# Vector-engine instruction streams: variance buffer preset in the layer norms, order of the last key group's rotary steps, and the per-trip step counts

A Trainium2 kernel in raw Bass, reviewed for correctness before it was run.

## The reference

~~~python
import numpy as np
import jax
import jax.numpy as jnp
def _softmax(x, axis=-1):
    return jax.nn.softmax(x, axis=axis)
def _gelu(x):
    return jax.nn.gelu(x, approximate=True)
def _silu(x):
    return jax.nn.silu(x)
def _sigmoid(x):
    return jax.nn.sigmoid(x)
def _layernorm(x, axis=-1, eps=1e-05):
    m = jnp.mean(x, axis=axis, keepdims=True)
    v = jnp.var(x, axis=axis, keepdims=True)
    return (x - m) / jnp.sqrt(v + eps)
def _scatter_add(tgt, idx, src, axis=0):
    return tgt.at[idx].add(src)
def _segment_sum(src, seg, n):
    return jax.ops.segment_sum(src, seg, n)
kernel_name = 'mk_xattn_ffn_d2_seqx_r8_f4271e'
def setup_inputs(seed: int=0):
    np.random.seed(seed)
    _w = jnp.asarray
    def _rec_inputs():
        import jax
        import jax.numpy as jnp
        _rk = jax.random.key(seed)
        x = 7.22e-05 + 1 * jax.random.normal(jax.random.fold_in(_rk, 1), (32, 128, 128), jnp.float32)
        _lenS = 128 - jax.random.randint(jax.random.fold_in(_rk, 7), (32,), 0, max(1, 128 // 4) + 1, jnp.int32)
        _lenS2 = 77 - jax.random.randint(jax.random.fold_in(_rk, 8), (32,), 0, max(1, 77 // 4) + 1, jnp.int32)
        _ctx_1024P = jax.random.normal(jax.random.fold_in(_rk, 11), (32, 16, 128), jnp.float32)
        _ctx_1024c = jax.random.dirichlet(jax.random.fold_in(_rk, 511), 0.3 * jnp.ones((16,), jnp.float32), (32, 77))
        _ctx_1024t = jnp.einsum('bsk,bkd->bsd', _ctx_1024c, _ctx_1024P)
        _ctx_1024t = _ctx_1024t * jax.lax.rsqrt(jnp.mean(jnp.square(_ctx_1024t)) + 1e-12) * 0.953939
        ctx_1024 = 4.13588e-05 + 0.999923 * (_ctx_1024t + 0.3 * jax.random.normal(jax.random.fold_in(_rk, 611), (32, 77, 128), jnp.float32))
        _validS = jnp.arange(128)[None, :] < _lenS[:, None]
        _validS2 = jnp.arange(77)[None, :] < _lenS2[:, None]
        _causal = jnp.tril(jnp.ones((128, 128), dtype=bool))
        mask_BxSxS2_ik0 = jnp.where(jnp.broadcast_to(_validS2[:, None, :], (32, 128, 77)), 0, 1).astype(jnp.int32)
        mask_1x1xSxS2_ik0 = jnp.where(jnp.broadcast_to(_validS2[0:1, None, None, :], (1, 1, 128, 77)), 0, 1).astype(jnp.int32)
        return (x, ctx_1024, mask_BxSxS2_ik0, mask_1x1xSxS2_ik0)
    x, ctx_1024, mask_BxSxS2_ik0, mask_1x1xSxS2_ik0 = _rec_inputs()
    def _L0_xattn_setup():
        import jax, jax.numpy as jnp
        import numpy as np
        INF = 1000000000.0
        N_HEAD, QK_DIM, V_DIM, D_MODEL = (16, 64, 64, 128)
        B, S = (4, 256)
        def rope(x):
            b, s, h, d = x.shape
            inv_freq = 1.0 / 10000.0 ** (jnp.arange(0, d, 2, dtype=jnp.float32) / d)
            ang = jnp.arange(s, dtype=jnp.float32)[:, None] * inv_freq
            cos = jnp.cos(ang)[None, :, None, :]
            sin = jnp.sin(ang)[None, :, None, :]
            x1, x2 = (x[..., 0::2], x[..., 1::2])
            out_even = x1 * cos - x2 * sin
            out_odd = x1 * sin + x2 * cos
            return jnp.stack([out_even, out_odd], axis=-1).reshape(x.shape)
        key = jax.random.key(seed)
        ks = jax.random.split(key, 8)
        q = jax.random.normal(ks[0], (B, S, D_MODEL), dtype=jnp.float32)
        k = jax.random.normal(ks[1], (B, S, D_MODEL), dtype=jnp.float32)
        v = jax.random.normal(ks[2], (B, S, D_MODEL), dtype=jnp.float32)
        sd = 1.0 / np.sqrt(D_MODEL)
        Wq = jax.random.normal(ks[3], (D_MODEL, N_HEAD * QK_DIM), dtype=jnp.float32) * sd
        Wk = jax.random.normal(ks[4], (D_MODEL, N_HEAD * QK_DIM), dtype=jnp.float32) * sd
        Wv = jax.random.normal(ks[5], (D_MODEL, N_HEAD * V_DIM), dtype=jnp.float32) * sd
        Wo = jax.random.normal(ks[6], (N_HEAD * V_DIM, D_MODEL), dtype=jnp.float32) * (1.0 / np.sqrt(N_HEAD * V_DIM))
        mask = jnp.broadcast_to(jnp.tril(jnp.ones((S, S), dtype=jnp.int32)), (B, S, S))
        return {'q': q, 'k': k, 'v': v, 'Wq': Wq, 'Wk': Wk, 'Wv': Wv, 'Wo': Wo, 'mask': mask}
    _L0_xattn_all = _L0_xattn_setup()
    _L0_xattn_in = {k: v for k, v in _L0_xattn_all.items() if k in ('Wq', 'Wk', 'Wv', 'Wo')}
    del _L0_xattn_all
    def _L0_ffn_setup():
        import jax, jax.numpy as jnp
        import numpy as np
        INT4_QMAX = 7.0
        def simulate_quantize_int4(w):
            scale = jnp.max(jnp.abs(w)) / INT4_QMAX
            q = jnp.clip(jnp.round(w / scale), -8.0, 7.0)
            return q * scale
        key = jax.random.key(seed)
        k_x, k_w, k_bias, k_a, k_b = jax.random.split(key, 5)
        d_in, features, rank = (128, 128, 16)
        x = jax.random.normal(k_x, (4, 1024, d_in), dtype=jnp.float32)
        kernel = jax.random.normal(k_w, (d_in, features), dtype=jnp.float32)
        bias = jax.random.normal(k_bias, (features,), dtype=jnp.float32)
        a = jax.random.normal(k_a, (d_in, rank), dtype=jnp.float32) * (1.0 / np.sqrt(d_in))
        b = jax.random.normal(k_b, (rank, features), dtype=jnp.float32) * 0.01
        return {'x': x, 'kernel': kernel, 'bias': bias, 'a': a, 'b': b}
    _L0_ffn_all = _L0_ffn_setup()
    _L0_ffn_in = {k: v for k, v in _L0_ffn_all.items() if k in ('kernel', 'bias', 'a', 'b')}
    del _L0_ffn_all
    def _L1_xattn_setup():
        import jax, jax.numpy as jnp
        import numpy as np
        B, T, D, H = (2, 256, 128, 16)
        DK = D // H
        key = jax.random.key(seed)
        ks = jax.random.split(key, 12)
        s = 1.0 / np.sqrt(D)
        inp = {'Q': jax.random.normal(ks[0], (B, T, D), jnp.float32), 'K': jax.random.normal(ks[1], (B, T, D), jnp.float32), 'V': jax.random.normal(ks[2], (B, T, D), jnp.float32), 'mask': jnp.tril(jnp.ones((T, T), jnp.int32))[None, None], 'Wq_w': jax.random.normal(ks[3], (D, D), jnp.float32) * s, 'Wq_b': jax.random.normal(ks[4], (D,), jnp.float32) * s, 'Wk_w': jax.random.normal(ks[5], (D, D), jnp.float32) * s, 'Wk_b': jax.random.normal(ks[6], (D,), jnp.float32) * s, 'Wv_w': jax.random.normal(ks[7], (D, D), jnp.float32) * s, 'Wv_b': jax.random.normal(ks[8], (D,), jnp.float32) * s, 'Wo_w': jax.random.normal(ks[9], (D, D), jnp.float32) * s, 'Wo_b': jax.random.normal(ks[10], (D,), jnp.float32) * s}
        return inp
    _L1_xattn_all = _L1_xattn_setup()
    _L1_xattn_in = {k: v for k, v in _L1_xattn_all.items() if k in ('Wq_w', 'Wq_b', 'Wk_w', 'Wk_b', 'Wv_w', 'Wv_b', 'Wo_w', 'Wo_b')}
    del _L1_xattn_all
    def _L1_ffn_setup():
        import jax, jax.numpy as jnp
        import numpy as np
        HIDDEN = 128
        INNER = 512
        def _weight_quant(w):
            scale = 1.0 / jnp.clip(jnp.mean(jnp.abs(w)), 1e-05)
            wq = jnp.clip(jnp.round(w * scale), -1.0, 1.0) / scale
            return w + jax.lax.stop_gradient(wq - w)
        def _act_quant(x):
            scale = 127.0 / jnp.clip(jnp.max(jnp.abs(x), axis=-1, keepdims=True), 1e-05)
            xq = jnp.clip(jnp.round(x * scale), -128.0, 127.0) / scale
            return x + jax.lax.stop_gradient(xq - x)
        def _bitlinear(x, w):
            return jnp.einsum('bsi,oi->bso', _act_quant(x), _weight_quant(w))
        key = jax.random.key(seed)
        k0, k1, k2, k3 = jax.random.split(key, 4)
        x = jax.random.normal(k0, (4, 256, HIDDEN), dtype=jnp.float32)
        w_gate = jax.random.normal(k1, (INNER, HIDDEN), dtype=jnp.float32) / np.sqrt(HIDDEN)
        w_up = jax.random.normal(k2, (INNER, HIDDEN), dtype=jnp.float32) / np.sqrt(HIDDEN)
        w_down = jax.random.normal(k3, (HIDDEN, INNER), dtype=jnp.float32) / np.sqrt(INNER)
        return {'x': x, 'w_gate': w_gate, 'w_up': w_up, 'w_down': w_down}
    _L1_ffn_all = _L1_ffn_setup()
    _L1_ffn_in = {k: v for k, v in _L1_ffn_all.items() if k in ('w_gate', 'w_up', 'w_down')}
    del _L1_ffn_all
    return {'x': x, 'ctx_1024': ctx_1024, 'mask_BxSxS2_ik0': mask_BxSxS2_ik0, 'mask_1x1xSxS2_ik0': mask_1x1xSxS2_ik0, 'L0_xattn_Wq': _L0_xattn_in['Wq'], 'L0_xattn_Wk': _L0_xattn_in['Wk'], 'L0_xattn_Wv': _L0_xattn_in['Wv'], 'L0_xattn_Wo': _L0_xattn_in['Wo'], 'L0_ffn_kernel': _L0_ffn_in['kernel'], 'L0_ffn_bias': _L0_ffn_in['bias'], 'L0_ffn_a': _L0_ffn_in['a'], 'L0_ffn_b': _L0_ffn_in['b'], 'L1_xattn_Wq_w': _L1_xattn_in['Wq_w'], 'L1_xattn_Wq_b': _L1_xattn_in['Wq_b'], 'L1_xattn_Wk_w': _L1_xattn_in['Wk_w'], 'L1_xattn_Wk_b': _L1_xattn_in['Wk_b'], 'L1_xattn_Wv_w': _L1_xattn_in['Wv_w'], 'L1_xattn_Wv_b': _L1_xattn_in['Wv_b'], 'L1_xattn_Wo_w': _L1_xattn_in['Wo_w'], 'L1_xattn_Wo_b': _L1_xattn_in['Wo_b'], 'L1_ffn_w_gate': _L1_ffn_in['w_gate'], 'L1_ffn_w_up': _L1_ffn_in['w_up'], 'L1_ffn_w_down': _L1_ffn_in['w_down']}
def reference(x, ctx_1024, mask_BxSxS2_ik0, mask_1x1xSxS2_ik0, L0_xattn_Wq, L0_xattn_Wk, L0_xattn_Wv, L0_xattn_Wo, L0_ffn_kernel, L0_ffn_bias, L0_ffn_a, L0_ffn_b, L1_xattn_Wq_w, L1_xattn_Wq_b, L1_xattn_Wk_w, L1_xattn_Wk_b, L1_xattn_Wv_w, L1_xattn_Wv_b, L1_xattn_Wo_w, L1_xattn_Wo_b, L1_ffn_w_gate, L1_ffn_w_up, L1_ffn_w_down):
    import jax
    import jax.numpy as jnp
    def _L0_xattn_ref(q, k, v, Wq, Wk, Wv, Wo, mask):
        import jax, jax.numpy as jnp
        import numpy as np
        INF = 1000000000.0
        N_HEAD, QK_DIM, V_DIM, D_MODEL = (16, 64, 64, 128)
        B, S = (4, 256)
        def rope(x):
            b, s, h, d = x.shape
            inv_freq = 1.0 / 10000.0 ** (jnp.arange(0, d, 2, dtype=jnp.float32) / d)
            ang = jnp.arange(s, dtype=jnp.float32)[:, None] * inv_freq
            cos = jnp.cos(ang)[None, :, None, :]
            sin = jnp.sin(ang)[None, :, None, :]
            x1, x2 = (x[..., 0::2], x[..., 1::2])
            out_even = x1 * cos - x2 * sin
            out_odd = x1 * sin + x2 * cos
            return jnp.stack([out_even, out_odd], axis=-1).reshape(x.shape)
        b, ql, _ = q.shape
        kl = k.shape[1]
        Q = (q @ Wq).reshape(b, ql, N_HEAD, QK_DIM)
        K = (k @ Wk).reshape(b, kl, N_HEAD, QK_DIM)
        V = (v @ Wv).reshape(b, kl, N_HEAD, V_DIM)
        Q, K = (rope(Q), rope(K))
        scale = QK_DIM ** 0.5
        attn = jnp.einsum('bqhd,bkhd->bhqk', Q / scale, K)
        attn = jnp.where(mask[:, None, :, :] == 0, -INF, attn)
        attn = jax.nn.softmax(attn, axis=-1)
        out = jnp.einsum('bhqk,bkhd->bqhd', attn, V).reshape(b, ql, N_HEAD * V_DIM)
        return out @ Wo
    def _L0_ffn_ref(x, kernel, bias, a, b):
        import jax, jax.numpy as jnp
        import numpy as np
        INT4_QMAX = 7.0
        def simulate_quantize_int4(w):
            scale = jnp.max(jnp.abs(w)) / INT4_QMAX
            q = jnp.clip(jnp.round(w / scale), -8.0, 7.0)
            return q * scale
        w = simulate_quantize_int4(kernel)
        y = jnp.einsum('bsd,df->bsf', x, w) + bias
        lora = jnp.einsum('bsr,rf->bsf', jnp.einsum('bsd,dr->bsr', x, a), b)
        return y + lora
    def _L1_xattn_ref(Q, K, V, mask, Wq_w, Wq_b, Wk_w, Wk_b, Wv_w, Wv_b, Wo_w, Wo_b):
        import jax, jax.numpy as jnp
        import numpy as np
        B, T, D, H = (2, 256, 128, 16)
        DK = D // H
        b, tq, c = Q.shape
        tk = K.shape[1]
        q = (Q @ Wq_w + Wq_b).reshape(b, tq, H, DK).transpose(0, 2, 1, 3)
        k = (K @ Wk_w + Wk_b).reshape(b, tk, H, DK).transpose(0, 2, 1, 3)
        v = (V @ Wv_w + Wv_b).reshape(b, tk, H, DK).transpose(0, 2, 1, 3)
        scores = jnp.einsum('bhqd,bhkd->bhqk', q, k) / jnp.sqrt(jnp.float32(DK))
        scores = jnp.where(mask == 0, jnp.float32(-1000000000.0), scores)
        attn = jax.nn.softmax(scores, axis=-1)
        out = jnp.einsum('bhqk,bhkd->bhqd', attn, v)
        out = out.transpose(0, 2, 1, 3).reshape(b, tq, c)
        return out @ Wo_w + Wo_b
    def _L1_ffn_ref(x, w_gate, w_up, w_down):
        import jax, jax.numpy as jnp
        import numpy as np
        HIDDEN = 128
        INNER = 512
        def _weight_quant(w):
            scale = 1.0 / jnp.clip(jnp.mean(jnp.abs(w)), 1e-05)
            wq = jnp.clip(jnp.round(w * scale), -1.0, 1.0) / scale
            return w + jax.lax.stop_gradient(wq - w)
        def _act_quant(x):
            scale = 127.0 / jnp.clip(jnp.max(jnp.abs(x), axis=-1, keepdims=True), 1e-05)
            xq = jnp.clip(jnp.round(x * scale), -128.0, 127.0) / scale
            return x + jax.lax.stop_gradient(xq - x)
        def _bitlinear(x, w):
            return jnp.einsum('bsi,oi->bso', _act_quant(x), _weight_quant(w))
        gate = jax.nn.silu(_bitlinear(x, w_gate))
        up = _bitlinear(x, w_up)
        return _bitlinear(gate * up, w_down)
    x = x + _L0_xattn_ref(_layernorm(x, axis=-1), ctx_1024, ctx_1024, L0_xattn_Wq, L0_xattn_Wk, L0_xattn_Wv, L0_xattn_Wo, mask_BxSxS2_ik0)
    x = x + _L0_ffn_ref(_layernorm(x, axis=-1), L0_ffn_kernel, L0_ffn_bias, L0_ffn_a, L0_ffn_b)
    x = x + _L1_xattn_ref(_layernorm(x, axis=-1), ctx_1024, ctx_1024, mask_1x1xSxS2_ik0, L1_xattn_Wq_w, L1_xattn_Wq_b, L1_xattn_Wk_w, L1_xattn_Wk_b, L1_xattn_Wv_w, L1_xattn_Wv_b, L1_xattn_Wo_w, L1_xattn_Wo_b)
    x = x + _L1_ffn_ref(_layernorm(x, axis=-1), L1_ffn_w_gate, L1_ffn_w_up, L1_ffn_w_down)
    return x
_drawn_inputs = setup_inputs
def setup_inputs(seed=0):
    import zlib
    import numpy as np
    out = dict(_drawn_inputs(seed))
    spreads = {}
    factors = {'L0_ffn_a': 8.0,
     'L0_ffn_b': 8.0,
     'L1_xattn_Wq_b': 8.0,
     'L1_xattn_Wk_b': 8.0,
     'L1_xattn_Wv_b': 6.63,
     'L1_xattn_Wo_b': 6.578,
     'L1_ffn_w_gate': 4.002,
     'L1_ffn_w_up': 3.674,
     'L1_ffn_w_down': 3.654}
    for name, (base, spread) in spreads.items():
        noise = np.random.default_rng([zlib.crc32(name.encode()), seed]).standard_normal(out[name].shape)
        drawn = base * np.exp(spread * noise) if base else spread * noise
        out[name] = jnp.asarray(drawn.astype(out[name].dtype))
    for name, factor in factors.items():
        out[name] = (out[name] * factor).astype(out[name].dtype)
    return out
~~~

## The kernel before

This version passed the check below.

Parts that the change does not touch are left out, as marked.

~~~python
import math
from contextlib import ExitStack
import numpy as np
import concourse.bass as bass
from concourse import mybir
ALU = mybir.AluOpType
ACT = mybir.ActivationFunctionType
F32 = mybir.dt.float32
BF16 = mybir.dt.bfloat16
F32R = mybir.dt.float32r
I32 = mybir.dt.int32
AX = mybir.AxisListType.X
R_ADD = bass.bass_isa.ReduceOp.add
R_MAX = bass.bass_isa.ReduceOp.max
B, S, D, KL = 32, 128, 128, 77
PAIRS = B // 2
H0, DK0 = 16, 64
H1, DK1 = 16, 8
TILES = H0 * DK0 // 128
FF = 512
EPS = 1e-5
MASKED = -float(2 ** 30)
MAGIC = 1.5 * 2.0 ** 23
CROW = 96
FOLD = CROW + H0
KP = 80
KM, KR = 64, 13
RPAD = 16
# ... lines 29 to 64 left out
class Steps:
# ... lines 66 to 70 left out
    def wait(self):
        self.engine.wait_ge(self.sem, self.base + self.n)
    def link(self, instruction):
        self.did(instruction)
        self.wait()
# ... lines 76 to 81 left out
def later_weights(nc, ctx, t):
    sb = lambda name, shape, dt: ctx.enter_context(nc.sbuf_tensor(name, shape, dt))
# ... lines 84 to 101 left out
    t["later_in"] = ctx.enter_context(nc.semaphore("later_in"))
    t["later_all"] = 16 * len(t["later_loads"])
class FfnWeights:
    def __init__(self, nc, ctx, t):
        sb = lambda name, shape, dt: ctx.enter_context(nc.sbuf_tensor("f0_" + name, shape, dt))
# ... lines 107 to 109 left out
        self.row_max, self.max_turned, self.max_read, self.lora_turned, self.lora_sbuf, self.lora_done, self.ready = (
            ctx.enter_context(nc.semaphore("f0_" + n))
# ... lines 112 to 116 left out
    def quantise(self, dve, steps, lora_bank, max_bank):
        vector, w, step = self.nc.vector, self.t["f0"]["w"], self.step
        dve.wait_ge(self.max_turned, 1)
        steps.link(vector.tensor_reduce(step[:, 0:1], max_bank[:, 0:D], AX, ALU.max))
        steps.link(vector.tensor_scalar(step[:, 1:2], step[:, 0:1], 1.0 / 7.0, None, ALU.mult))
        steps.link(vector.reciprocal(self.inverse[:], step[:, 1:2]))
        steps.link(vector.tensor_scalar(w[:], w[:], self.inverse[:, 0:1], MAGIC, ALU.mult, ALU.add))
        steps.link(vector.tensor_scalar(w[:], w[:], MAGIC, 7.0, ALU.subtract, ALU.min))
        steps.link(vector.tensor_scalar(w[:], w[:], -8.0, step[:, 1:2], ALU.max, ALU.mult))
        dve.wait_ge(self.lora_turned, 1)
        vector.tensor_copy(self.lora_aT[:], lora_bank[0:16, 0:D]).then_inc(self.lora_sbuf, 1)
# ... lines 128 to 140 left out
class Layer1Start:
    def __init__(self, nc, ctx, t):
        sb = lambda name, shape, dt: ctx.enter_context(nc.sbuf_tensor("s1_" + name, shape, dt))
        sem = lambda name: ctx.enter_context(nc.semaphore("s1_" + name))
# ... lines 145 to 148 left out
        self.st6, self.mv = sb("st6", [S, 2, 6], F32), sb("mv", [S, 2, 2], F32)
        self.var, self.rstd = sb("var", [S, 2], F32), sb("rstd", [S, 2], F32)
        self.xhat = sb("xhat", [S, 2, D], F32)
        self.masks_ready, self.stats_ready, self.rstd_ready, self.xhat_ready, self.bias_added, self.turned = (
            sem(n) for n in ("masks_ready", "stats_ready", "rstd_ready", "xhat_ready", "bias_added", "turned"))
    def masks(self, dve, steps):
        vector, am, kept = self.nc.vector, self.am, self.kept
        dve.wait_ge(self.t["later_in"], self.t["later_all"])
        steps.link(vector.memset(am[:], 0.0))
        steps.did(vector.memset(self.ampad[:], MASKED))
        steps.link(vector.tensor_scalar(am[:, 0:KL], self.t["a1"]["mask"][:], 0.0, MASKED, ALU.is_equal, ALU.mult))
        steps.did(vector.tensor_copy(self.ampad[:, 0:KL], am[:, 0:KL]))
        steps.link(vector.tensor_reduce(kept[:], am[:, 0:KL], AX, ALU.max))
        steps.link(vector.tensor_scalar(kept[:], kept[:], -1.0, float(np.float32(1) / np.sqrt(np.float32(DK1))),
                                        ALU.is_ge, ALU.mult))
        vector.tensor_scalar(self.kept_row[:], self.t["ident"][:], 0.0, kept[:, 0:1], ALU.mult, ALU.add).then_inc(
            self.masks_ready, 1)
    def statistics(self, steps, p):
        vector = self.nc.vector
        for j in range(2):
            steps.did(vector.bn_stats(self.st6[:, j, :], self.t["x"][:, 2 * p + j, :]))
        steps.wait()
        for j in range(2):
            steps.did(vector.bn_aggr(self.mv[:, j, :], self.st6[:, j, :]))
        steps.wait()
        vector.tensor_scalar(self.var[:], self.mv[:, :, 1], EPS, None, ALU.add).then_inc(self.stats_ready, 1)
    def deviation(self, pool, p):
        pool.wait_ge(self.stats_ready, p + 1)
        self.nc.gpsimd.tensor_tensor(self.rstd[:], self.var[:], self.t["minus_half"][:, 0:2], ALU.pow).then_inc(
            self.rstd_ready, 1)
    def rows(self, dve, steps, p):
        dve.wait_ge(self.rstd_ready, p + 1)
        dve.wait_ge(self.turned, p)
        for j in range(2):
            last = self.nc.vector.tensor_scalar(self.xhat[:, j, :], self.t["x"][:, 2 * p + j, :], self.mv[:, j, 0:1],
                                                self.rstd[:, j:j + 1], ALU.subtract, ALU.mult)
            if j == 0:
                steps.did(last)
# ... lines 187 to 192 left out
class LastFfnFront:
    G = 4
    def __init__(self, nc, ctx, t):
        sb = lambda name, shape, dt: ctx.enter_context(nc.sbuf_tensor("f1_" + name, shape, dt))
        sem = lambda name: ctx.enter_context(nc.semaphore("f1_" + name))
        G, NC = self.G, FF // 128
# ... lines 199 to 204 left out
        self.st6, self.mv = sb("st6", [S, G, 6], F32), sb("mv", [S, G, 2], F32)
        self.var, self.rstd = sb("var", [S, G], F32), sb("rstd", [S, G, 1], F32)
        self.xhat = sb("xhat", [S, G, D], F32)
        self.x_max, self.x_step, self.x_scale = sb("x_max", [S, G], F32), sb("x_step", [S, G], F32), sb("x_scale", [S, G, 1], F32)
# ... lines 209 to 232 left out
    def weight_steps(self, dve, steps, bank):
        vector = self.nc.vector
        dve.wait_ge(self.w_means, 1)
        steps.link(vector.tensor_reduce(self.w_mean[:], bank[:, 0:3 * D].rearrange("p (n d) -> p n d", d=D), AX, ALU.add))
        steps.link(vector.tensor_scalar(self.w_mean[:], self.w_mean[:], 1.0 / (FF * D), 1e-5, ALU.mult, ALU.max))
        steps.did(vector.tensor_scalar(self.down_step[:], self.w_mean[:, 2:3], 1.0 / 127.0, None, ALU.mult))
        steps.link(vector.reciprocal(self.w_inv[:], self.w_mean[:]))
    def quantise_weight(self, steps, n):
        vector, w = self.nc.vector, self.w_in[n]
        steps.link(vector.tensor_scalar(w[:], w[:], self.w_inv[:, n:n + 1], MAGIC, ALU.mult, ALU.add))
        steps.link(vector.tensor_scalar(w[:], w[:], MAGIC, 1.0, ALU.subtract, ALU.min))
        vector.tensor_scalar(self.w_q[n][:], w[:], -1.0, None, ALU.max).then_inc(self.w_quant, 1)
    def turn_weight(self, pe, n, bank):
        pe.wait_ge(self.w_quant, n + 1)
        pe.wait_ge(self.w_ready, n)
        for c in range(FF // 128):
            last = self.nc.tensor.transpose(bank[:].bitcast(BF16)[:, 128 * c:128 * c + 128], self.w_q[n][:, c, :],
                                            self.t["identb"][:])
        last.then_inc(self.w_turned, 1)
    def copy_weight(self, act, n, bank):
        act.wait_ge(self.w_turned, n + 1)
        self.nc.scalar.copy(self.wT[n][:], bank[:].bitcast(BF16)[:, 0:FF].rearrange("p (c d) -> p c d", d=128)).then_inc(
            self.w_ready, 1)
    def gather(self, steps, g):
        for j in range(self.G):
            steps.did(self.nc.vector.bn_stats(self.st6[:, j, :], self.t["x"][:, self.G * g + j, :]))
    def aggregate(self, steps):
        vector = self.nc.vector
        steps.wait()
        for j in range(self.G):
            steps.did(vector.bn_aggr(self.mv[:, j, :], self.st6[:, j, :]))
    def variances(self, steps):
        vector = self.nc.vector
        steps.wait()
        vector.tensor_scalar(self.var[:], self.mv[:, :, 1], EPS, None, ALU.add).then_inc(self.stats_ready, 1)
    def inverse_deviation(self, pool, steps, g):
        pool.wait_ge(self.stats_ready, g + 1)
        steps.did(self.nc.gpsimd.tensor_tensor(self.rstd[:, :, 0], self.var[:], self.t["minus_half"][:, 0:self.G], ALU.pow))
    def normalised_rows(self, pool, steps, g):
        G, gpsimd, xhat = self.G, self.nc.gpsimd, self.xhat
        steps.wait()
        steps.link(gpsimd.tensor_tensor(xhat[:], self.t["x"][:, bass.ds(G * g, G), :],
                                        self.mv[:, :, 0:1].broadcast_to([S, G, D]), ALU.subtract))
        gpsimd.tensor_tensor(xhat[:], xhat[:], self.rstd[:].broadcast_to([S, G, D]), ALU.mult).then_inc(self.xhat_ready, 1)
    def row_maxima(self, dve, steps, g):
        dve.wait_ge(self.xhat_ready, g + 1)
        steps.did(self.nc.vector.tensor_reduce(self.x_max[:], self.xhat[:], AX, ALU.max, apply_absolute_value=True))
    def row_steps(self, steps, half):
        vector, x_step = self.nc.vector, self.x_step
        steps.wait()
        steps.link(vector.tensor_scalar(x_step[:], self.x_max[:], 1e-5, 1.0 / 127.0, ALU.max, ALU.mult))
        steps.did(vector.tensor_scalar(self.g_step[half][:], x_step[:], self.w_mean[:, 0:1], None, ALU.mult))
        steps.did(vector.tensor_scalar(self.u_step[half][:], x_step[:], self.w_mean[:, 1:2], None, ALU.mult))
        vector.reciprocal(self.x_scale[:, :, 0], x_step[:]).then_inc(self.scale_ready, 1)
    def round_rows(self, pool, steps, g):
        pool.wait_ge(self.x_turned, g)
        pool.wait_ge(self.scale_ready, g + 1)
        steps.link(self.nc.gpsimd.tensor_tensor(self.xt[:], self.xhat[:], self.x_scale[:].broadcast_to([S, self.G, D]),
                                                ALU.mult))
        self.nc.gpsimd.tensor_tensor(self.xt[:], self.xt[:], self.plus_magic[:].broadcast_to([S, self.G, D]),
                                     ALU.add).then_inc(self.xt_ready, 1)
def layer0_attention(nc, ctx, t):
    sb = lambda name, shape, dt: ctx.enter_context(nc.sbuf_tensor("a0_" + name, shape, dt))
    sem = lambda name: ctx.enter_context(nc.semaphore("a0_" + name))
    x = t["x"]
    wq, wk, wv = (sb(n, [128, 1024], F32) for n in ("wq", "wk", "wv"))
    wo = sb("wo", [128, TILES, D], F32)
    rope = sb("rope", [128, 4, S], F32)
    fold_w = sb("fold_w", [FOLD, H0, KL], BF16)
    ctx_in = [sb(f"ctx_in{i}", [KL, 2, D], F32) for i in range(2)]
# ... lines 303 to 308 left out
    ctxT_hi, ctxT_lo = ([sb(f"ctxT_{n}{i}", [D, 2 * KL], F32R) for i in range(2)] for n in ("hi", "lo"))
    k_turned_all, k_straight_all = sb("k_turned", [128, 924], F32), sb("k_straight", [128, 924], F32)
    turned_all, straight_all = sb("turned", [128, 1536], F32), sb("straight", [128, 1536], F32)
    k_turned, k_straight = ([a[:, 462 * i:462 * i + 462] for i in range(2)] for a in (k_turned_all, k_straight_all))
    turned, straight = ([a[:, 512 * i:512 * i + 512] for i in range(3)] for a in (turned_all, straight_all))
    qr = [sb(f"qr{i}", [128, TILES, 2, S], F32) for i in range(2)]
# ... lines 315 to 325 left out
    kept = sb("kept", [S, 2], F32)
    var = sb("var", [S, 2], F32)
    rstd = sb("rstd", [S, 2], F32)
    scale = sb("scale", [S, 2], F32)
    flat = lambda a: a[:].rearrange("p a b c -> p (a b c)")
    t["spent"] = dict(wq=wq, wv=wv, wk=wk, k_turned=k_turned_all, k_straight=k_straight_all, turned=turned_all,
                      straight=straight_all, qr0=flat(qr[0]), kr0=flat(kr[0]), qr1=flat(qr[1]), kr1=flat(kr[1]),
                      out_n=out_n[:].rearrange("p a b -> p (a b)"), oTn=oTn[:].rearrange("p a b -> p (a b)"))
    bank = t["bank"]
    pa, ps, po = bank[0:2], bank[2:5], bank[5:8]
    first_weights_in, weights_in, inputs_in = sem("first_weights_in"), sem("weights_in"), [sem(f"inputs_in{i}") for i in range(2)]
    WEIGHTS = 16 * 4
# ... lines 338 to 348 left out
    X_CHUNKS = 8
    TURN, Q_TASK, K_TASK, V_TASK = (0, -1), ((0, 0), (1, 0), (0, 1), (0, 2)), ((1, 2), (0, 3), (1, 3)), ((1, 1), (0, 4), (1, 4), (1, 5))
    Q_GROUPS = len(Q_TASK)
    K_GROUPS = ((0, 3), (3, 6), (6, 8))
    SM_BANK = (1, 2, 0)
    SM_COUNT = (lambda b: 2 * b, lambda b: 2 * b, lambda b: 4 * b)
    SM_HEADS = ((0, 2, 4, 6, 8, 10), (1, 3, 5, 7, 9, 11), (12, 14, 13, 15))
    SM_ORDER = ((2, 0), (1, 0), (2, 1), (1, 1), (0, 0), (1, 2), (0, 1), (1, 3), (0, 2), (1, 4), (0, 3), (1, 5),
                (0, 4), (2, 2), (0, 5), (2, 3))
    FOLD_COUNT = lambda b: 4 * b + 1
    ST_BANK = (0, 1, 2, 0)
    ST_COUNT = (lambda b: 4 * b + 2, lambda b: 2 * b + 1, lambda b: 2 * b + 1, lambda b: 4 * b + 3)
    ST_HEADS = ((0, 2, 4, 6), (1, 3, 5, 7), (8, 10, 12, 14), (9, 11, 13, 15))
    PROBS_SLOT = {h: 4 * g + i for g in range(4) for i, h in enumerate(ST_HEADS[g])}
    PV_HEADS = (range(0, 6), range(6, 12), range(12, 16))
    PV_GROUPS = ((0, 1), (2, 3), ())
    VW = DK0 + 1
    HALVES = (slice(0, S // 2), slice(S // 2, S))
    def pairs_loop(engine, slot, steps=None, per=0):
        for p in (0, 1):
            slot(2 * p, p, p % 2, 0, True)
# ... lines 370 to 393 left out
    def sync(sp, second):
# ... lines 395 to 397 left out
        load(0, 0)
        for dst, src in ((wq[:], t["Wq0"]), (rope[:], t["c_rope"])):
            sp.dma_start(dst, src).then_inc(first_weights_in, 16)
        for dst, src in ((wk[:], t["Wk0"]), (wv[:], t["Wv0"]), (wo[:], t["Wo0"].rearrange("(t p) n -> p t n", p=128)), (fold_w[:], t["c_fold0"])):
# ... lines 402 to 410 left out
        def load_next(p, P):
# ... lines 412 to 414 left out
            load(p + 2, P)
        pairs_loop(sp, slot)
    def gpsimd(pool, second):
        steps = Steps(pool, pool_step)
# ... lines 419 to 423 left out
        def pre(p):
            pool.wait_ge(stats_ready, p + 1)
            nc.gpsimd.tensor_tensor(rstd[:], var[:], t["minus_half"][:, 0:2], ALU.pow).then_inc(rstd_ready, 1)
        def rope_turn(p, P, k):
            pool.wait_ge(a_free[Q_TASK[k][0]], a_count(p, Q_TASK[k]) + 1)
            tv = turned[k % 3][:].rearrange("p (n s) -> p n s", s=S)
            sv = straight[k % 3][:].rearrange("p (n s) -> p n s", s=S)
            steps.link(nc.gpsimd.tensor_tensor(tv, tv, rope[:, 1:2, :].broadcast_to([128, 4, S]), ALU.mult))
            nc.gpsimd.tensor_tensor(qr[P][:, 2 * k:2 * k + 2, :, :].rearrange("p t j s -> p (t j) s"), sv, tv,
                                    ALU.add).then_inc(roped, 1)
        def rope_keys(p, P, k):
            lo, hi = K_GROUPS[k]
            n = 2 * (hi - lo)
            pool.wait_ge(a_free[K_TASK[k][0]], a_count(p, K_TASK[k]) + 1)
            tv = k_turned[k % 2][:, 0:n * KL].rearrange("p (n s) -> p n s", s=KL)
            steps.link(nc.gpsimd.tensor_tensor(tv, tv, rope[:, 3:4, 0:KL].broadcast_to([128, n, KL]), ALU.mult))
            nc.gpsimd.tensor_tensor(kr[P][:, lo:hi, :, :].rearrange("p t j s -> p (t j s)"), k_straight[k % 2][:, 0:n * KL],
                                    k_turned[k % 2][:, 0:n * KL], ALU.add).then_inc(k_roped, 1)
        pre(0)
        for k in range(Q_GROUPS):
# ... lines 444 to 448 left out
        def slot(b, p, P, j, more):
# ... lines 450 to 456 left out
                    t["start"].deviation(pool, 0)
            elif more:
                for k in range(2):
                    rope_keys(p + 1, 1 - P, k)
        pairs_loop(pool, slot, steps, 12)
    def vector(dve, second):
        steps = Steps(dve, dve_step)
        def masks(p, P):
            dve.wait_ge(inputs_in[P], 32 * (p // 2) + 32 if isinstance(p, int) else (p - P) * 16 + 32)
            steps.link(nc.vector.tensor_scalar(am[P][:, :, 0:KL], mask_in[P][:], 0.0, MASKED, ALU.is_equal, ALU.mult))
            steps.did(nc.vector.tensor_reduce(kept[:], am[P][:, :, 0:KL], AX, ALU.max))
        def statistics(p):
            for j in range(2):
                steps.did(nc.vector.bn_stats(st6[:, j, :], x[:, 2 * p + j, :]))
            steps.wait()
            for j in range(2):
                steps.did(nc.vector.bn_aggr(mv[:, j, :], st6[:, j, :]))
            steps.wait()
            nc.vector.tensor_scalar(var[:], mv[:, :, 1], EPS, None, ALU.add).then_inc(stats_ready, 1)
        def normalised_rows(p):
            steps.wait()
            dve.wait_ge(rstd_ready, p + 1)
            for j in range(2):
                steps.did(nc.vector.tensor_scalar(scale[:, j:j + 1], kept[:, j:j + 1], -1.0, rstd[:, j:j + 1],
                                                  ALU.is_ge, ALU.mult))
            steps.wait()
            for j in range(2):
                last = nc.vector.tensor_scalar(xhat[:, j, :], x[:, 2 * p + j, :], mv[:, j, 0:1], scale[:, j:j + 1],
                                               ALU.subtract, ALU.mult)
                if j == 0:
                    steps.did(last)
            last.then_inc(xhat_ready, 1)
        def split_turned(p, P):
            dve.wait_ge(hi_ready, p + 1)
            nc.vector.tensor_tensor(xT_lo[:], pa[0][:, 0:2 * S], xT_hi[:].bitcast(F32), ALU.subtract).then_inc(a_free[0], 1)
            nc.vector.tensor_tensor(ctxT_lo[P][:], ctxT[:], ctxT_hi[P][:].bitcast(F32), ALU.subtract).then_inc(ctx_ready, 1)
        def rope_queries(p, P, k):
            T = Q_TASK[k]
            bk = T[0]
            dve.wait_ge(a_full[bk], a_count(p, T) + 1)
            dve.wait_ge(roped, Q_GROUPS * p + max(k - 2, 0))
            pv = pa[bk][:]
            steps.did(nc.vector.tensor_tensor(
                straight[k % 3][:].rearrange("p (n s) -> p n s", s=S), pv.rearrange("p (n s) -> p n s", s=S),
                rope[:, 0:1, :].broadcast_to([128, 4, S]), ALU.mult))
            nc.vector.stream_shuffle(turned[k % 3][:], pv,
                                     mask=[lane ^ 1 for lane in range(32)]).then_inc(a_free[bk], 1)
        def rope_keys(p, P, k):
            T, (lo, hi) = K_TASK[k], K_GROUPS[k]
            bk, n = T[0], 2 * (hi - lo)
            dve.wait_ge(a_full[bk], a_count(p, T) + 1)
            dve.wait_ge(k_roped, 2 * p)
            pv = pa[bk][:, 0:n * KL]
            sv = k_straight[k % 2][:, 0:n * KL].rearrange("p (n s) -> p n s", s=KL)
            steps.did(nc.vector.tensor_tensor(sv, pv.rearrange("p (n s) -> p n s", s=KL),
                                              rope[:, 2:3, 0:KL].broadcast_to([128, n, KL]), ALU.mult))
            nc.vector.stream_shuffle(k_turned[k % 2][:, 0:n * KL], pv,
                                     mask=[lane ^ 1 for lane in range(32)]).then_inc(a_free[bk], 1)
        def rope_last_keys(p, P):
            T, (lo, hi) = K_TASK[2], K_GROUPS[2]
            bk, n = T[0], 2 * (hi - lo)
            dve.wait_ge(a_full[bk], a_count(p, T) + 1)
            dve.wait_ge(k_roped, 2 * p + 1)
            pv = pa[bk][:, 0:n * KL]
            view = lambda a: a[:, 0:n * KL].rearrange("p (n s) -> p n s", s=KL)
            steps.did(nc.vector.tensor_tensor(view(k_straight[0]), view(pa[bk]),
                                              rope[:, 2:3, 0:KL].broadcast_to([128, n, KL]), ALU.mult))
            steps.link(nc.vector.tensor_tensor(view(k_turned[0]), view(pa[bk]),
                                               rope[:, 3:4, 0:KL].broadcast_to([128, n, KL]), ALU.mult))
            steps.link(nc.vector.stream_shuffle(pv, k_turned[0][:, 0:n * KL], mask=[lane ^ 1 for lane in range(32)]))
            nc.vector.tensor_tensor(kr[P][:, lo:hi, :, :].rearrange("p t j s -> p (t j s)"), k_straight[0][:, 0:n * KL],
                                    pv, ALU.subtract).then_inc(a_free[bk], 1)
        def maxima(b, P, j):
            for m in range(3):
                bk = SM_BANK[m]
                dve.wait_ge(s_full[bk], SM_COUNT[m](b) + 1)
                n, first = len(SM_HEADS[m]), CROW + SM_HEADS[m][0]
                if m < 2:
                    rows = am[P][:, j, first:first + 2 * n - 1:2]
                else:
                    rows = am[P][:, j, first:first + 4].rearrange("p (i e) -> p e i", e=2)
                nc.vector.tensor_reduce(rows, ps[bk][:, 0:n * KL].rearrange("p (h k) -> p h k", k=KL),
                                        AX, ALU.max).then_inc(s_free[bk], 1)
        def normalise(b):
            dve.wait_ge(values_full, 2 * b + 1)
            pv = t["bank56"][:].rearrange("p (r z) -> p r z", r=2)[:, :, 0:6 * VW].rearrange("p r (h d) -> p r h d", d=VW)
            steps.link(nc.vector.reciprocal(rec[:, 0:12, :].rearrange("p (r h) a -> p r h a", r=2), pv[:, :, :, DK0:]))
            nc.vector.tensor_tensor(out_n[:, 0:12, :].rearrange("p (r h) d -> p r h d", r=2), pv[:, :, :, 0:DK0],
                                    rec[:, 0:12, :].rearrange("p (r h) a -> p r h a", r=2).broadcast_to([S, 2, 6, DK0]),
                                    ALU.mult).then_inc(normalised, 1)
            dve.wait_ge(values_full, 2 * b + 2)
            pv = po[2][:, 0:4 * VW].rearrange("p (h d) -> p h d", d=VW)
            steps.link(nc.vector.reciprocal(rec[:, 12:16, :], pv[:, :, DK0:]))
            nc.vector.tensor_tensor(out_n[:, 12:16, :], pv[:, :, 0:DK0], rec[:, 12:16, :].broadcast_to([S, 4, DK0]),
                                    ALU.mult).then_inc(normalised, 1)
# ... lines 552 to 613 left out
                    t["start"].rows(dve, steps, 0)
                if last_pair(p):
                    next(second)
                if more:
                    rope_last_keys(p + 1, 1 - P)
                residual(b - 1)
                if pair(p, 1):
                    t["ffn_weights"].add_lora(dve, po[1])
                if last_pair(p):
                    next(second)
                normalise(b)
                if more:
                    maxima(b + 1, 1 - P, 0)
                if more_pre(p):
                    split_turned(p + 2, P)
        pairs_loop(dve, slot, steps, 44)
        next(second)
        residual(B - 1)
    def scalar(act, second):
        def transposed(p, P):
            act.wait_ge(a_full[0], a_count(p, TURN) + 1)
            nc.scalar.copy(ctxT[:], pa[0][:, 2 * S:2 * S + 2 * KL])
            nc.scalar.copy(ctxT_hi[P][:], pa[0][:, 2 * S:2 * S + 2 * KL])
            nc.scalar.copy(xT_hi[:], pa[0][:, 0:2 * S]).then_inc(hi_ready, 1)
        def values_in(p, P, v):
            bk = V_TASK[v][0]
            act.wait_ge(a_full[bk], a_count(p, V_TASK[v]) + 1)
            nc.scalar.copy(vs[P][:, v // 2, 8 * (v % 2):8 * (v % 2) + 8, 0:DK0],
                           pa[bk][0:KL, :].rearrange("p (h d) -> p h d", d=DK0)).then_inc(a_free[bk], 1)
        def cast_queries(p, P, k):
            act.wait_ge(roped, Q_GROUPS * p + k + 1)
# ... lines 645 to 910 left out
def layer1_attention(nc, ctx, t):
    sb = lambda name, shape, dt: ctx.enter_context(nc.sbuf_tensor("a1_" + name, shape, dt))
    sem = lambda name: ctx.enter_context(nc.semaphore("a1_" + name))
# ... lines 914 to 955 left out
    SCORES = (ps[0][:], ps[1][:], pr[:, 256:512])
    TURNED, PROJECTED = po[:, 256:256 + S], po[:, 384:384 + D]
    MAXIMA = px[0][:].bitcast(BF16)[0:FOLD, 0:S]
    HALVES = (slice(0, S // 2), slice(S // 2, S))
    BLK, HALF, EIGHTH = (blocks[:, 0:8], blocks[:, 8:10], blocks[:, 10:18])
    FEATURES = (slice(0, D // 2), slice(D // 2, D))
    def pairs_loop(engine, slot, steps=None, per=0):
        for p in (0, 1):
            for j in range(2):
# ... lines 965 to 990 left out
    def sync(sp):
# ... lines 992 to 999 left out
        load(1, 1)
        pairs_loop(sp, slot)
        yield
    def gpsimd(pool):
# ... lines 1004 to 1016 left out
        def deviation(p):
            pool.wait_ge(stats_ready, p + 1)
            nc.gpsimd.tensor_tensor(rstd[:], var[:], t["minus_half"][:, 0:2], ALU.pow).then_inc(rstd_ready, 1)
        def out_bias(p):
            pool.wait_ge(setup, 3)
# ... lines 1022 to 1051 left out
        def slot(b, p, P, j, more):
# ... lines 1053 to 1064 left out
                front.magic(pool)
                front.inverse_deviation(pool, steps, 0)
                front.normalised_rows(pool, steps, 0)
            if j == 0 and last_pairs(p, 1):
                front.round_rows(pool, steps, 0)
        pairs_loop(pool, slot, steps, 4)
        yield
    def vector(dve):
        steps = Steps(dve, dve_step)
        def statistics(p):
            dve.wait_ge(fold_set, 1)
            dve.wait_ge(f_done, p + 1)
            for j in range(2):
                steps.did(nc.vector.bn_stats(st6[:, j, :], x[:, 2 * p + j, :]))
            steps.wait()
            for j in range(2):
                steps.did(nc.vector.bn_aggr(mv[:, j, :], st6[:, j, :]))
            steps.wait()
            nc.vector.tensor_scalar(var[:], mv[:, :, 1], EPS, None, ALU.add).then_inc(stats_ready, 1)
        def normalised_rows(p):
            dve.wait_ge(rstd_ready, p + 1)
            dve.wait_ge(turned_in, p)
            for j in range(2):
                last = nc.vector.tensor_scalar(xhat[:, j, :], x[:, 2 * p + j, :], mv[:, j, 0:1], rstd[:, j:j + 1],
                                               ALU.subtract, ALU.mult)
                if j == 0:
                    steps.did(last)
            last.then_inc(xhat_ready, 1)
        def queries(p, P):
            dve.wait_ge(k_ready, p + 1)
            nc.vector.scalar_tensor_tensor(q1[P][:], pa[:, 0:2 * S].rearrange("p (j s) -> p j s", s=S), bq[:, 0:1],
                                           kept_all[:], ALU.add, ALU.mult).then_inc(q_ready, 1)
        def maxima(b):
# ... lines 1098 to 1101 left out
            dve.wait_ge(x_full[2], b + 1)
            steps.link(nc.vector.tensor_reduce(max_r[:], pr[:, 0:256].rearrange("p (h k) -> p h k", k=RPAD), AX, ALU.max))
            nc.vector.tensor_tensor(row_max, max_m[:], max_r[:], ALU.max).then_inc(maxima_ready, 1)
        def normalise(b):
            dve.wait_ge(o_full[0], b + 1)
            pv = po[:, 0:H1 * (DK1 + 1)].rearrange("p (h d) -> p h d", d=DK1 + 1)
            steps.link(nc.vector.reciprocal(rec[:], pv[:, :, DK1:]))
            nc.vector.tensor_tensor(out_n[:], pv[:, :, 0:DK1], rec[:].broadcast_to([S, H1, DK1]),
                                    ALU.mult).then_inc(o_free[0], 1)
# ... lines 1111 to 1157 left out
                maxima(b + 1)
            if j == 0 and more:
                queries(p + 1, 1 - P)
            if last_pairs(p, 2):
                if j == 0:
                    front.weight_sums(dve, steps)
                    front.gather(steps, 0)
                    front.aggregate(steps)
                    front.variances(steps)
                else:
                    front.weight_steps(dve, steps, pm)
                    front.quantise_weight(steps, 0)
            if last_pairs(p, 1) and j == 0:
                front.row_maxima(dve, steps, 0)
                front.row_steps(steps, 0)
        pairs_loop(dve, slot, steps, 36)
        normalise(B - 1)
        residual(B - 1)
    def scalar(act):
        def transposed(p, P):
            act.wait_ge(a_turned, p + 1)
            nc.scalar.copy(xT[:], pa[:, 0:2 * S])
            nc.scalar.copy(ctxT[:], pa[:, 2 * S:2 * S + 2 * KL]).then_inc(turned_in, 1)
        def repeat_context(p):
            act.wait_ge(turned_in, p + 1)
            view = ctxT[:].rearrange("p (j a k) -> p j a k", j=2, a=1)
            nc.scalar.copy(ctx2[:], view[:, :, :, 0:KM].broadcast_to([D, 2, 2, KM]))
            nc.scalar.copy(ctx8[:, :, :, 0:KR], view[:, :, :, KM:KL].broadcast_to([D, 2, 8, KR])).then_inc(ctx_repeated, 1)
        def keys_in(p):
            act.wait_ge(qk_full, p + 1)
            act.wait_ge(keys_ready[1], p)
            nc.scalar.activation(k1[:], pa[:, 2 * S:2 * S + 2 * KL].rearrange("p (j k) -> p j k", k=KL), ACT.Identity,
                                 bias=bk[:, 0:1]).then_inc(k_ready, 1)
        def values_in(p):
            act.wait_ge(values_full, p + 1)
            act.wait_ge(vals_ready, 2 * p)
            nc.scalar.copy(vtmp[:].rearrange("p j m d -> p (j m d)"), pa[:]).then_inc(vals_in, 1)
        def cast_queries(p, P):
            act.wait_ge(q_ready, p + 1)
# ... lines 1197 to 1229 left out
        def slot(b, p, P, j, more):
# ... lines 1231 to 1249 left out
            if last_pairs(p, 1):
                front.copy_weight(act, j, pm)
        pairs_loop(act, slot)
        front.copy_weight(act, 2, pm)
        turned_out(B - 1)
    def tensor(pe):
        def transposes(p, P):
# ... lines 1257 to 1259 left out
            for j in range(2):
                nc.tensor.transpose(pa[:, j * S:(j + 1) * S], xhat[:, j, :], t["ident"][:])
            for j in range(2):
                last = nc.tensor.transpose(pa[:, 2 * S + j * KL:2 * S + (j + 1) * KL], ctx_in[P][:, j, :],
                                           t["ident"][0:KL, 0:KL])
            last.then_inc(a_turned, 1)
        def queries_keys(p):
            pe.wait_ge(turned_in, p + 1)
            nc.tensor.matmul(pa[:, 0:2 * S], wq[:], xT[:], start=True, stop=True)
            nc.tensor.matmul(pa[:, 2 * S:2 * S + 2 * KL], wk[:], ctxT[:], start=True, stop=True).then_inc(qk_full, 1)
        def values_rows(p):
            pe.wait_ge(q_ready, p + 1)
# ... lines 1272 to 1328 left out
        def values(b, p, P, j):
# ... lines 1330 to 1333 left out
            N = DK1 + 1
# ... lines 1335 to 1426 left out
def layer1_ffn(nc, ctx, t):
    sb = lambda name, shape, dt: ctx.enter_context(nc.sbuf_tensor("f1_" + name, shape, dt))
    sem = lambda name: ctx.enter_context(nc.semaphore("f1_" + name))
    x, bank = t["x"], t["bank"]
    G = 4
    TURNS, UNITS = B // G, B // 2
    NC = FF // 128
# ... lines 1434 to 1448 left out
    pX, pU, pG, pH, pY = bank[0], (bank[1], bank[4]), bank[2:4], bank[5:7], bank[7]
    def units_loop(engine, slot, steps=None, per=0):
        def turn(g, half):
            for h in range(2):
# ... lines 1453 to 1476 left out
    def gpsimd(pool):
# ... lines 1478 to 1481 left out
        def slot(g, u, h, half):
            if there(g + 2):
# ... lines 1484 to 1486 left out
                else:
                    front.round_rows(pool, steps, g + 2)
        units_loop(pool, slot, steps, 6)
    def vector(dve):
        steps = Steps(dve, dve_step)
# ... lines 1492 to 1523 left out
                front.gather(steps, g + 2)
            if next_unit(u):
                hidden(u + 1, 1 - h, half if h == 0 else 1 - half, 0)
            if rows:
                if h == 0:
                    front.aggregate(steps)
                else:
                    front.row_maxima(dve, steps, g + 2)
            if next_unit(u):
                hidden(u + 1, 1 - h, half if h == 0 else 1 - half, 1)
            if rows:
                if h == 0:
                    front.variances(steps)
                else:
                    front.row_steps(steps, half)
        units_loop(dve, slot, steps, 36)
        dve.wait_ge(y_full, 2 * UNITS)
        for e in range(2):
            residual(UNITS - 1, 1, e)
    def scalar(act):
        act.wait_ge(front.magic_set, 2)
        def rows_in(g):
            act.wait_ge(x_turned, g + 1)
            nc.scalar.activation(xqT[:], pX[:].rearrange("p (j s) -> p j s", s=S), ACT.Identity,
                                 bias=minus_magic[:, 0:1]).then_inc(xqT_ready, 1)
        def gate(u, h, half):
            for e in range(2):
                if not (isinstance(u, int) and u == 0):
                    act.wait_ge(h_free, 2 * (u - 1) + e + 1)
                act.wait_ge(gate_full, 2 * u + e + 1)
                nc.scalar.activation(silu[:, e, :], pG[e][:], ACT.Silu,
# ... lines 1555 to 1567 left out
        def slot(g, u, h, half):
# ... lines 1569 to 1573 left out
            hidden_in(u)
        units_loop(act, slot)
    def tensor(pe):
        pe.wait_ge(front.w_ready, 3)
# ... lines 1578 to 1613 left out
        def slot(g, u, h, half):
# ... lines 1615 to 1622 left out
            turn_hidden(u)
        units_loop(pe, slot)
        down(UNITS - 1, 1)
    return dict(sync=sync, gpsimd=gpsimd, vector=vector, scalar=scalar, tensor=tensor)
def build(nc, t):
    with ExitStack() as top:
        sb = lambda name, shape, dt: top.enter_context(nc.sbuf_tensor(name, shape, dt))
# ... lines 1630 to 1633 left out
        single = [top.enter_context(nc.psum_tensor(f"bank{i}", [128, 512], F32)) for i in range(5)]
        t["bank56"] = top.enter_context(nc.psum_tensor("bank56", [128, 1024], F32))
        single.append(top.enter_context(nc.psum_tensor("bank7", [128, 512], F32)))
        t["bank"] = [*single[0:5], t["bank56"][:, 0:512], t["bank56"][:, 512:1024], single[5]]
        t["ids_in"] = top.enter_context(nc.semaphore("ids_in"))
        t["x_out"] = top.enter_context(nc.semaphore("x_out"))
# ... lines 1640 to 1666 left out
INPUTS = {
# ... lines 1668 to 1674 left out
def kernel(**inputs):
# ... lines 1676 to 1680 left out
    for name, a in {**named, **constants()}.items():
        arrays["in_" + name] = a
        t[name] = nc.dram_tensor("in_" + name, a.shape, mybir.dt.from_np(a.dtype), kind="ExternalInput").ap()
    for name in ("c_idb", "c_fold0", "c_fold1"):
        t[name] = t[name].bitcast(BF16)
    t["out"] = nc.dram_tensor("out", (B, S, D), F32, kind="ExternalOutput").ap()
# ... lines 1687 to 1689 left out
~~~

## The change

Each layer-norm statistics block now presets its small variance buffer to EPS before aggregation, counted on the Vector engine's own step semaphore. The last key group of the layer 0 rotary embedding issues the sine product first and the cosine product second, so that the cosine product fills the time before the lane shuffle. The per-trip step totals handed to the loops are raised to match the added instructions.

~~~diff
--- before.py
+++ after.py
@@ -167,8 +167,9 @@
         vector = self.nc.vector
         for j in range(2):
             steps.did(vector.bn_stats(self.st6[:, j, :], self.t["x"][:, 2 * p + j, :]))
         steps.wait()
+        steps.did(vector.memset(self.var[:], EPS))
         for j in range(2):
             steps.did(vector.bn_aggr(self.mv[:, j, :], self.st6[:, j, :]))
         steps.wait()
         vector.tensor_scalar(self.var[:], self.mv[:, :, 1], EPS, None, ALU.add).then_inc(self.stats_ready, 1)
@@ -258,8 +259,9 @@
             steps.did(self.nc.vector.bn_stats(self.st6[:, j, :], self.t["x"][:, self.G * g + j, :]))
     def aggregate(self, steps):
         vector = self.nc.vector
         steps.wait()
+        steps.did(vector.memset(self.var[:], EPS))
         for j in range(self.G):
             steps.did(vector.bn_aggr(self.mv[:, j, :], self.st6[:, j, :]))
     def variances(self, steps):
         vector = self.nc.vector
@@ -468,8 +470,9 @@
         def statistics(p):
             for j in range(2):
                 steps.did(nc.vector.bn_stats(st6[:, j, :], x[:, 2 * p + j, :]))
             steps.wait()
+            steps.did(nc.vector.memset(var[:], EPS))
             for j in range(2):
                 steps.did(nc.vector.bn_aggr(mv[:, j, :], st6[:, j, :]))
             steps.wait()
             nc.vector.tensor_scalar(var[:], mv[:, :, 1], EPS, None, ALU.add).then_inc(stats_ready, 1)
@@ -518,12 +521,12 @@
             dve.wait_ge(a_full[bk], a_count(p, T) + 1)
             dve.wait_ge(k_roped, 2 * p + 1)
             pv = pa[bk][:, 0:n * KL]
             view = lambda a: a[:, 0:n * KL].rearrange("p (n s) -> p n s", s=KL)
+            steps.link(nc.vector.tensor_tensor(view(k_turned[0]), view(pa[bk]),
+                                               rope[:, 3:4, 0:KL].broadcast_to([128, n, KL]), ALU.mult))
             steps.did(nc.vector.tensor_tensor(view(k_straight[0]), view(pa[bk]),
                                               rope[:, 2:3, 0:KL].broadcast_to([128, n, KL]), ALU.mult))
-            steps.link(nc.vector.tensor_tensor(view(k_turned[0]), view(pa[bk]),
-                                               rope[:, 3:4, 0:KL].broadcast_to([128, n, KL]), ALU.mult))
             steps.link(nc.vector.stream_shuffle(pv, k_turned[0][:, 0:n * KL], mask=[lane ^ 1 for lane in range(32)]))
             nc.vector.tensor_tensor(kr[P][:, lo:hi, :, :].rearrange("p t j s -> p (t j s)"), k_straight[0][:, 0:n * KL],
                                     pv, ALU.subtract).then_inc(a_free[bk], 1)
         def maxima(b, P, j):
@@ -625,9 +628,9 @@
                 if more:
                     maxima(b + 1, 1 - P, 0)
                 if more_pre(p):
                     split_turned(p + 2, P)
-        pairs_loop(dve, slot, steps, 44)
+        pairs_loop(dve, slot, steps, 46)
         next(second)
         residual(B - 1)
     def scalar(act, second):
         def transposed(p, P):
@@ -1076,8 +1079,9 @@
             dve.wait_ge(f_done, p + 1)
             for j in range(2):
                 steps.did(nc.vector.bn_stats(st6[:, j, :], x[:, 2 * p + j, :]))
             steps.wait()
+            steps.did(nc.vector.memset(var[:], EPS))
             for j in range(2):
                 steps.did(nc.vector.bn_aggr(mv[:, j, :], st6[:, j, :]))
             steps.wait()
             nc.vector.tensor_scalar(var[:], mv[:, :, 1], EPS, None, ALU.add).then_inc(stats_ready, 1)
@@ -1169,9 +1173,9 @@
                     front.quantise_weight(steps, 0)
             if last_pairs(p, 1) and j == 0:
                 front.row_maxima(dve, steps, 0)
                 front.row_steps(steps, 0)
-        pairs_loop(dve, slot, steps, 36)
+        pairs_loop(dve, slot, steps, 40)
         normalise(B - 1)
         residual(B - 1)
     def scalar(act):
         def transposed(p, P):
@@ -1535,9 +1539,9 @@
                 if h == 0:
                     front.variances(steps)
                 else:
                     front.row_steps(steps, half)
-        units_loop(dve, slot, steps, 36)
+        units_loop(dve, slot, steps, 38)
         dve.wait_ge(y_full, 2 * UNITS)
         for e in range(2):
             residual(UNITS - 1, 1, e)
     def scalar(act):
~~~

## The check

The check is the build for the chip, then a run in the instruction-level simulator with its race detector on. The run must end, and the outputs must be finite and agree with the reference within bounds. The ways it can end:

A. it passes
B. a data race: two accesses to the same memory (SBUF, PSUM or DRAM) that nothing orders, a PSUM bank conflict among them
C. a semaphore race: a wait that different increments can meet, or an increment or clear that is not ordered with a wait and can change what the wait sees
D. deadlock or hang: instructions wait on each other for ever, whether the build finds the cycle, the simulator stops, or the run times out
E. NaN or inf turns up in an output or on the way
F. wrong values: finite, but they differ from the reference by more than the check allows
G. a read of memory that was never written or still holds another tile's data, or an access out of bounds
H. the build refuses the kernel: no space, an operand or instruction that the hardware rules do not allow, or a check of the builder such as low-precision accumulation
I. the chip stops the program with an error

## The review, before the run

**Step counts, layer 0.** The visible steps per pair are:
- `masks` 2, `statistics` 4, `normalised_rows` 3
- `rope_queries` 4, `rope_keys` 2, `rope_last_keys` 3
- `normalise` 2 × 2

That is 22, and two pairs per trip give the old 44. One memset per pair gives 46, which matches. The swap in `rope_last_keys` leaves its count at 3.

**Step counts, layer 1 attention.** The new value is 40, not 38, which looks odd. The layer's own statistics and rows give 4 + 1. `maxima` gives 3 × 2 if the omitted lines hold one counted reduction per score bank. `normalise` gives 1 × 2. That is 13, while 36 / 2 is 18. The missing 5 are exactly `Layer1Start.statistics` plus `rows`, whose `p` argument suggests they run every pair. Both statistics blocks gained a memset, so +2 per pair and +4 per trip gives 40. This is inferred, since the call lines are omitted.

**Step counts, last FFN.** `aggregate` runs once per turn. The Pool's 6 is 3 × 2, so a trip holds two turns, and 36 + 2 = 38 matches. Calls in unrolled pairs raise `n` by themselves.

**The memset of `var`.**
- Pool reads `var` in the `ALU.pow` instruction. The Vector engine waits `rstd_ready, p + 1` before reading single-buffered `mv`, and the next `bn_aggr` must come after that read. The memset sits beside that `bn_aggr`, so it also follows the wait.
- In `LastFfnFront`, `row_maxima` waits `xhat_ready`. Pool raises it only after waiting for its own read of `var`.
- The memset and the later `tensor_scalar` into `var` are separated by `steps.wait()`, which now covers the memset.
- The value is fully overwritten, so the numerics are unchanged. Shape and dtype are legal.

**`rope_last_keys`.** Before, the order was `did(k_straight)`, `link(k_turned)`, `link(stream_shuffle(pv, ...))`. The wait inside the `k_turned` link covered both products. Both reads of `pa[bk]` had therefore finished before the shuffle overwrote `pv`, which is the same bank and columns.

Now `link(k_turned)` comes first. Its wait covers only the sine product. Then `steps.did(... view(k_straight[0]), view(pa[bk]) ...)` is issued with no wait, and the next instruction is `stream_shuffle(pv, k_turned[0]...)`. With s steps before the call, the last wait seen by the shuffle is s + 1, while the `k_straight` product raises s + 2. Nothing orders that product's read of `pa[bk][:, 0:n * KL]` with the shuffle's write. With `K_GROUPS[2]` = (6, 8), n = 4, so 308 columns on 128 partitions overlap.

The shuffle's own source is safe, because `k_turned` was waited for. The final subtraction is also safe, because the shuffle's link waits for s + 3. `a_free` still comes last.

The remaining question is whether program order on one engine suffices. The Trainium skill's VectorE page says the drain between Vector operations does not make a same-engine read-after-write safe. It does not settle a write after a read, and an in-order stream would probably return the right numbers. This kernel, however, puts a wait between conflicting Vector accesses even where only write order matters. For example, `steps.link(vector.memset(am[:], 0.0))` precedes the rewrite of `am`. That suggests the detector does not take same-engine issue order as ordering.

**Other classes.** No wait target exceeds the increments by these counts, so a hang is unlikely. No new allocation or operand form appears. The values in the simulator should be unchanged.

The place that deserves the least trust is the unwaited cosine product before the in-place shuffle in `rope_last_keys`.

Chances: A 35%, B 56%, C 1%, D 4%, E 0.5%, F 1.5%, G 0.5%, H 1%, I 0.5%.

Forecast: B

## The result

The version failed with a data race.

~~~text
RaceCondition: Single-core race (core 0)
WRITE(bank1) without proper synchronization with prior op READ(bank1) which is DVE instruction #42, but this WRITE is only synchronized with DVE instructions through #41.
Prior Instruction I-783 : DVE TensorTensor wait:S[a0_dve_step]>=27 out=[dt.float32@a0_k_straight_set:[[924, 128], [1, 308]]] in=[dt.float32@bank1_set:[[512, 128], [1, 308]], dt.float32@a0_rope_set+256:[[512, 128], [0, 4], [1, 77]]] op=AluOpType.mult  update:S[a0_dve_step]++1
Current Instruction I-784 : DVE StreamShuffle out=[dt.float32@bank1_set:[[512, 128], [1, 308]]] in=[dt.float32@a0_k_turned_set:[[924, 128], [1, 308]]] mask=(1, 0, 3, 2, 5, 4, 7, 6, 9, 8, 11, 10, 13, 12, 15, 14, 17, 16, 19, 18, 21, 20, 23, 22, 25, 24, 27, 26, 29, 28, 31, 30)  update:S[a0_dve_step]++1
~~~

## The repair

A later version passed the same check. Against the failing version:

~~~diff
--- before.py
+++ after.py
@@ -518,23 +518,24 @@
         def rope_last_keys(p, P):
             T, (lo, hi) = K_TASK[2], K_GROUPS[2]
             bk, n = T[0], 2 * (hi - lo)
             dve.wait_ge(a_full[bk], a_count(p, T) + 1)
             dve.wait_ge(k_roped, 2 * p + 1)
             pv = pa[bk][:, 0:n * KL]
             view = lambda a: a[:, 0:n * KL].rearrange("p (n s) -> p n s", s=KL)
             steps.link(nc.vector.tensor_tensor(view(k_turned[0]), view(pa[bk]),
                                                rope[:, 3:4, 0:KL].broadcast_to([128, n, KL]), ALU.mult))
-            steps.did(nc.vector.tensor_tensor(view(k_straight[0]), view(pa[bk]),
+            steps.did(nc.vector.tensor_tensor(view(pa[bk]), view(pa[bk]),
                                               rope[:, 2:3, 0:KL].broadcast_to([128, n, KL]), ALU.mult))
-            steps.link(nc.vector.stream_shuffle(pv, k_turned[0][:, 0:n * KL], mask=[lane ^ 1 for lane in range(32)]))
-            nc.vector.tensor_tensor(kr[P][:, lo:hi, :, :].rearrange("p t j s -> p (t j s)"), k_straight[0][:, 0:n * KL],
-                                    pv, ALU.subtract).then_inc(a_free[bk], 1)
+            steps.link(nc.vector.stream_shuffle(k_straight[0][:, 0:n * KL], k_turned[0][:, 0:n * KL],
+                                                mask=[lane ^ 1 for lane in range(32)]))
+            nc.vector.tensor_tensor(kr[P][:, lo:hi, :, :].rearrange("p t j s -> p (t j s)"), pv,
+                                    k_straight[0][:, 0:n * KL], ALU.subtract).then_inc(a_free[bk], 1)
         def maxima(b, P, j):
             for m in range(3):
                 bk = SM_BANK[m]
                 dve.wait_ge(s_full[bk], SM_COUNT[m](b) + 1)
                 n, first = len(SM_HEADS[m]), CROW + SM_HEADS[m][0]
                 if m < 2:
                     rows = am[P][:, j, first:first + 2 * n - 1:2]
                 else:
                     rows = am[P][:, j, first:first + 4].rearrange("p (i e) -> p e i", e=2)
~~~

## Why

The fault is in `rope_last_keys`, where the change swapped the two products and left the shuffle after them as it was. All four Vector instructions use one PSUM region: `pv = pa[bk][:, 0:n * KL]`. `K_TASK[2]` is `(1, 3)`, so `bk` is 1. `K_GROUPS[2]` is `(6, 8)`, so n is 4 and the region is 4 × 77 = 308 columns. The message names the same place: `bank1` with `[1, 308]`.

`steps.link` counts an instruction and then waits for it. `steps.did` counts it without waiting. The events in the failing version are these:

1. The sine product reads the bank and writes `k_turned[0]`. Its link makes the next Vector instruction wait for it.
2. The cosine product (I-783) reads the bank and writes `k_straight[0]`. It carries that wait, `S[a0_dve_step]>=27`, and itself raises the semaphore by one. It is issued with `did`, so nothing waits for it before the shuffle.
3. The shuffle (I-784) is printed with no wait at all. It writes `pv`, the 308 columns that the cosine product reads.

The last value waited for before the shuffle is therefore 27, and the cosine product's increment comes after it. This is the message's statement that the write is "only synchronized with DVE instructions through #41", while the prior read is "#42". That #41 is the sine product follows from the link directly in front; the message does not print that instruction.

The version before had the same instructions the other way round. There `did` was on the cosine product and `link` on the sine product. Since `wait` uses the running count `self.base + self.n`, that one wait covered both reads of the bank before the shuffle overwrote it. The swap moved the wait to between the products.

The repair keeps the sine product first and changes where results go. The cosine product now writes in place, `view(pa[bk])` from `view(pa[bk])`. Its write comes after the sine product's link, so the earlier read of the bank has finished. The shuffle now writes `k_straight[0]` and reads `k_turned[0]`, neither of which the cosine product touches, so the two need no order between them. The link on the shuffle then waits for both before the subtraction reads `pv` and `k_straight[0]`. The operands keep their roles, cosine part minus shuffled sine part, so the values are the same.

The new write to `k_straight[0]` falls after `dve.wait_ge(k_roped, 2 * p + 1)`, as the cosine product's write did before. That wait covers the Pool's reading of the buffer for key group 0. This removes the conflict itself; it does not merely silence the check.

A smaller cure would turn the cosine product's `steps.did` into `steps.link`, leaving the rest (not run). It would put a wait before the shuffle again and give up the overlap.

The memsets of `var` and the totals 46, 40 and 38 have nothing to do with the fault. The repair leaves them alone, and the repaired version passes. No run shows the swap alone or the memsets alone.

## On a chip

Nothing shown settles whether a chip would return wrong values. If the shuffle's writes overtook the cosine product's reads, the last two key tiles would get wrong rotary products; but the PSUM page calls VectorE's queue strict FIFO, and the shuffle's data must first pass the pipeline, so harm looks unlikely. The stale results on the skill's VectorE page were measured for a read after a write on one engine, not for a write after a read.

## The review in hindsight

The review named the fault and the right letter. The deciding step was to count what the moved wait still covers: "the last wait seen by the shuffle is s + 1, while the `k_straight` product raises s + 2". The tool's message has this shape, with a wait at 27 on the cosine product and none on the shuffle. The overlap of 308 columns was also worked out correctly from `K_GROUPS[2]`.

The open question was whether the detector accepts issue order on one engine. The review answered it from the code: `steps.link(vector.memset(am[:], 0.0))` puts a wait before a plain rewrite of the same buffer. The run confirmed that the detector also asks for a wait at a write after a read on the Vector engine.

The step totals, inferred for layer 1 from calls that are not printed, were left unchanged by the repair that passed. No real flaw stands out.

## What to carry to other kernels

When instructions on one engine are reordered, check where each wait now falls: a wait on a running count does not cover what is issued after the last instruction it counts, so moving a counted instruction behind the waited one takes it out of the cover. Look above all at an instruction that overwrites its neighbours' input in place. The race detector here does not take issue order on the Vector engine as ordering, even for a write after a read. Sending the later result to a buffer that the unwaited instruction does not touch can keep the overlap; then check that every earlier reader and writer of that buffer is already waited for, as `k_roped` does here for the Pool.
